# A change to a kernel

A Trainium2 kernel in raw Bass. Each change is traced through the code before it is run; then its result is given, and at the end why.

## The inputs

From the reference program:

~~~python
kernel_name = 'mk_conv_preact_d1_conv_nchw1024_r2_cbe761'
_drawn_inputs = setup_inputs
def setup_inputs(seed: int=0):
    np.random.seed(seed)
    _w = jnp.asarray
    def _rec_inputs():
        import jax
        import jax.numpy as jnp
        _gk = jax.random.key(seed)
        x = -8.268e-05 + 0.9999 * jax.random.normal(jax.random.fold_in(_gk, 1), (32, 512, 28, 28), jnp.float32)
        return x
    x = _rec_inputs()
    def _L0_conv_setup():
        import jax, jax.numpy as jnp
        import numpy as np
        GROUPS = 4
        WEIGHT_LEVELS = 16
        ACT_LEVELS = 16
        BN_EPS = 1e-05
        def ste_round(v):
            return v + jax.lax.stop_gradient(jnp.round(v) - v)
        key = jax.random.key(seed)
        k_x, k_w = jax.random.split(key)
        B, C, H, W = (32, 512, 28, 28)
        Cg = C // GROUPS
        x = jax.random.normal(k_x, (B, C, H, W), dtype=jnp.float32)
        weight = jax.random.normal(k_w, (C, Cg), dtype=jnp.float32) * 0.05
        return {'x': x, 'weight': weight, 'lW': jnp.float32(-0.15), 'uW': jnp.float32(0.15), 'lA': jnp.float32(-2.0), 'uA': jnp.float32(2.0), 'gamma': jnp.ones((C,), jnp.float32), 'beta': jnp.zeros((C,), jnp.float32), 'running_mean': jnp.zeros((C,), jnp.float32), 'running_var': jnp.ones((C,), jnp.float32)}
    _L0_conv_all = _L0_conv_setup()
    _L0_conv_in = {k: v for k, v in _L0_conv_all.items() if k in ('weight', 'lW', 'uW', 'lA', 'uA', 'gamma', 'beta', 'running_mean', 'running_var')}
    del _L0_conv_all
    return {'x': x, 'L0_conv_weight': _L0_conv_in['weight'], 'L0_conv_lW': _L0_conv_in['lW'], 'L0_conv_uW': _L0_conv_in['uW'], 'L0_conv_lA': _L0_conv_in['lA'], 'L0_conv_uA': _L0_conv_in['uA'], 'L0_conv_gamma': _L0_conv_in['gamma'], 'L0_conv_beta': _L0_conv_in['beta'], 'L0_conv_running_mean': _L0_conv_in['running_mean'], 'L0_conv_running_var': _L0_conv_in['running_var']}
def setup_inputs(seed=0):
    import zlib
    import numpy as np
    out = dict(_drawn_inputs(seed))
    spreads = {'L0_conv_gamma': (1.0, 0.2),
     'L0_conv_beta': (0.0, 0.28),
     'L0_conv_running_mean': (0.0, 0.271),
     'L0_conv_running_var': (1.0, 0.2)}
    factors = {}
    for name, (base, spread) in spreads.items():
        noise = np.random.default_rng([zlib.crc32(name.encode()), seed]).standard_normal(out[name].shape)
        drawn = base * np.exp(spread * noise) if base else spread * noise
        out[name] = jnp.asarray(drawn.astype(out[name].dtype))
    for name, factor in factors.items():
        out[name] = (out[name] * factor).astype(out[name].dtype)
    return out
~~~

## The kernel

This version passes the check below. Lines that stand in the diff are not repeated here, as marked.

~~~python
from contextlib import ExitStack
import concourse.bass as bass
from concourse import mybir
ALU = mybir.AluOpType
ACT = mybir.ActivationFunctionType
AXIS = mybir.AxisListType
F32 = mybir.dt.float32
BF16 = mybir.dt.bfloat16
I16 = mybir.dt.int16
P = 128
CONV_GROUPS = 4
NORM_GROUPS = 32
NORM_EPS = 1e-5
BN_EPS = 1e-5
LEVELS = 16
TOP = float(LEVELS - 1)
RING = 12
# ... lines 18 to 29 stand in the diff
    B, C, H, W = x.shape
    G = CONV_GROUPS
    HW = H * W
    HALF = HW // 2
    PER_NORM = C // NORM_GROUPS
# ... lines 35 to 42 stand in the diff
        return 2 if n == 0 else 3
    def affine_on_act(n):
        return 2 if n >= B - HELPED else 0
    def y_pool_until(n):
        return sum(G - affine_on_act(i) for i in range(n + 1))
    def y_act_until(n):
        return sum(affine_on_act(i) for i in range(n + 1))
    def q_act_until(n):
        return sum(quant_on_act(i) for i in range(n + 1))
    def q_pool_until(n):
        return sum(G - quant_on_act(i) for i in range(n + 1))
    def squares_until(u):
        return sum(2 * (G - stats_on_dve(i)) for i in range(u + 1))
    def squares_before(n):
# ... lines 57 to 64 stand in the diff
        def ps(name, shape, dtype):
            return ctx.enter_context(nc.psum_tensor(name, shape, dtype))
        def sem(name):
            return ctx.enter_context(nc.semaphore(name))
        images = sb("images", [P, RING, G, HW], F32)
# ... lines 70 to 96 stand in the diff
        bounds = cols[:, 4]
        w_rng = sb("w_rng", [P, 2], F32)
        a_rng = sb("a_rng", [P, 2], F32)
        bn = sb("bn", [P, 5, G], F32)
        floor = sb("floor", [P, G], F32)
        eps = sb("eps", [P, 2], F32)
        early = sb("early", [P, 1], F32)
        ident = sb("ident", [P, P], F32)
        avg = sb("avg", [P, P], F32)
        avg_one = sb("avg_one", [P, P], F32)
        avg_n = sb("avg_n", [P, P], F32)
        prod = ps("prod", [P, SETS, 2, 512], F32)
        mean_ps = ps("mean_ps", [P, 512], F32)
# ... lines 110 to 119 stand in the diff
        consts_done = sem("consts_done")
        cols_turned = sem("cols_turned")
        cols_done = sem("cols_done")
        ranges_done = sem("ranges_done")
        floor_done = sem("floor_done")
        w_scaled = sem("w_scaled")
        w_turned = sem("w_turned")
        w_ready = sem("w_ready")
        prep_step = sem("prep_step")
        consts_step = sem("consts_step")
        bn_done = sem("bn_done")
        bn_summed = sem("bn_summed")
        summed = sem("summed")
        squared = sem("squared")
        mean_done = sem("mean_done")
        gmean_done = sem("gmean_done")
        dev_step = sem("dev_step")
        dev_done = sem("dev_done")
        var_done = sem("var_done")
        std_done = sem("std_done")
        rough_done = sem("rough_done")
        coef_step = sem("coef_step")
        coef_done = sem("coef_done")
        q_act = sem("q_act")
        q_pool = sem("q_pool")
        capped = sem("capped")
        multiplied = sem("multiplied")
        y_pool = sem("y_pool")
        y_act = sem("y_act")
        final = sem("final")
# ... lines 150 to 184 stand in the diff
            act.dma_start(limit_row[:], limits).then_inc(limits_in, DMA)
# ... lines 186 to 192 stand in the diff
                if first or n < SINGLE:
# ... lines 194 to 237 stand in the diff
            def image_sums(n):
                for g in range(stats_on_dve(n // 2), G):
                    take_sum(n, g)
            def image_squares(n):
                for g in range(stats_on_dve(n // 2), G):
                    take_squares(n, g)
            def image_stats(n):
                image_sums(n)
                image_squares(n)
# ... lines 247 to 264 stand in the diff
                        image_sums(m)
                    if u < PAIRS:
                        deviation(u)
                    if m < B:
                        image_squares(m)
                    for g in range(G - affine_on_act(n + 1), G):
                        affine(n + 1, g)
                else:
                    for g in range(G - affine_on_act(n + 1), G):
                        affine(n + 1, g)
# ... lines 275 to 281 stand in the diff
            step = [0]
            def chained(ins):
                step[0] += 1
                ins.then_inc(consts_step, 1)
                pool.wait_ge(consts_step, step[0])
            nc.gpsimd.memset(eps[:, 0:1], NORM_EPS)
            nc.gpsimd.memset(eps[:, 1:2], 0.5 * NORM_EPS).then_inc(eps_done, 1)
            nc.gpsimd.memset(three_halves[:], 1.5)
            nc.gpsimd.memset(one_row[:], 1.0)
            nc.gpsimd.memset(coef_add[:, 0, 0], 0.0)
            nc.gpsimd.memset(coef_add[:, 0, 1], 1.0)
            nc.gpsimd.memset(coef_mul[:, 0, 1:2], 1.0)
            nc.gpsimd.memset(coef_mul[:, 1, 1:2], -1.0)
            nc.gpsimd.memset(minus_half[:], -0.5)
            nc.gpsimd.memset(ident[:], 0.0)
# ... lines 297 to 310 stand in the diff
            nc.gpsimd.tensor_scalar(bn[:, 3], bn[:, 2], 1.0 / (TOP * TOP), None, ALU.mult)
            chained(nc.gpsimd.tensor_tensor(bn[:, 4], bn[:, 2], cols[:, 2], ALU.mult))
            nc.gpsimd.tensor_tensor(floor[:], bn[:, 4], cols[:, 1], ALU.subtract).then_inc(floor_done, 1)
# ... lines 314 to 333 stand in the diff
                pool.wait_ge(coef_step, LINKS * u + k)
            def coefficients(u):
                par = u % 2
                pool.wait_ge(rough_done, u + 1)
                if u >= 2:
# ... lines 339 to 358 stand in the diff
                                        ALU.add).then_inc(y_pool, 1)
            def quantise(n):
                u, j = n // 2, n % 2
                if j == 0:
# ... lines 363 to 369 stand in the diff
                                            ALU.add).then_inc(q_pool, 1)
            deviations(0)
            pool.wait_ge(ranges_done, 1)
            coefficients(0)
            quantise(0)
            for n in range(-1, B - 1):
                mine = G - affine_on_act(n + 1)
                if n % 2 == 0 and (n + 2) // 2 < PAIRS:
                    coefficients((n + 2) // 2)
                for g in range(mine):
                    affine(n + 1, g)
                    if n % 2 and g == 0 and (n + 3) // 2 < PAIRS:
                        deviations((n + 3) // 2)
                if n + 2 < B:
                    quantise(n + 2)
        @block.vector
        def _(dve):
            step = [0]
            def chained(ins):
                step[0] += 1
                ins.then_inc(prep_step, 1)
                dve.wait_ge(prep_step, step[0])
            def half_stats(n, g, h):
                u, j = n // 2, n % 2
                if h == 0 and (g == 0 or n < SINGLE):
                    wait_image(dve, n, g)
                if (j, g, h) == (0, 0, 0) and u >= 2:
                    dve.wait_ge(dev_done, u - 1)
                two = stats[:, u % 2, j, g, 2 * h:2 * h + 2].rearrange("p s k -> p (s k)")
                nc.vector.bn_stats(two, images[:, n % RING, g, h * HALF:(h + 1) * HALF]).then_inc(bn_done, 1)
# ... lines 400 to 409 stand in the diff
                dve.wait_ge(q_act, q_act_until(n))
# ... lines 411 to 419 stand in the diff
            def image_stats(n):
                for g in range(stats_on_dve(n // 2)):
                    for h in range(2):
                        half_stats(n, g, h)
            def rough_rstd(u):
                dve.wait_ge(std_done, u + 1)
                nc.vector.reciprocal(rough[:], std[:]).then_inc(rough_done, 1)
# ... lines 427 to 434 stand in the diff
            chained(nc.vector.reciprocal(a_rng[:, 1:2], a_rng[:, 0:1]))
            nc.vector.tensor_scalar(coef_mul[:, 0, 0:1], a_rng[:, 1:2], TOP, None, ALU.mult)
            nc.vector.tensor_scalar(coef_mul[:, 1, 0:1], a_rng[:, 1:2], -TOP, None, ALU.mult)
            nc.vector.tensor_scalar(coef_add[:, 1, 0], a_rng[:, 1:2].to_broadcast([P, 2 * G]), bounds[:, 2:3], -TOP,
# ... lines 439 to 460 stand in the diff
            group_stats(2, 2)
            image_stats(3)
            sum_stats(1)
            cap(0)
            image_stats(4)
            for n in range(B):
                m = n + AHEAD
                finish(n, 0)
                finish(n, 1)
                if n == 0:
                    rough_rstd(1)
# ... lines 472 to 484 stand in the diff
                    rough_rstd((n + 3) // 2)
# ... lines 486 to 547 stand in the diff
            pe.wait_ge(w_ready, 1)
# ... lines 549 to 563 stand in the diff
    import numpy as np
    import concourse.bacc as bacc
    from concourse.bass_utils import run_bass_kernel_spmd
    nc = bacc.Bacc("TRN2", target_bir_lowering=False, num_devices=1)
    arrays = {
        "in_x": np.ascontiguousarray(inputs["x"]),
        "in_weight": np.ascontiguousarray(inputs["L0_conv_weight"]),
        "in_limits": np.stack([np.asarray(inputs[n]).reshape(1) for n in _LIMITS], axis=1),
        "in_channel_params": np.stack([np.asarray(inputs[n]) for n in _CHANNEL_PARAMS]),
    }
    args = [nc.dram_tensor(n, a.shape, mybir.dt.from_np(a.dtype), kind="ExternalInput").ap() for n, a in arrays.items()]
    args.append(nc.dram_tensor("out", arrays["in_x"].shape, F32, kind="ExternalOutput").ap())
    fused_norm_quantised_conv(nc, *args)
    result = run_bass_kernel_spmd(nc, [arrays], core_ids=[0])
    return result.results[0]["out"]
~~~

## The check

Each version is built for the chip and then run in the instruction-level simulator with its race detector on. The run must end, and the outputs must be finite and agree with the reference within bounds. A version can fail by a data race, a semaphore race, a deadlock, NaN or inf, wrong values, a read of memory that it has not written, or a refusal by the build. The simulator fills memory that was never written with NaN and refuses most reads of bytes that still belong to an earlier tile.

## Change 1, to the kernel above

~~~diff
--- before.py
+++ after.py
@@ -18,12 +18,12 @@
 PARTS = 3
 AHEAD = 5
 SINGLE = 2
-HELPED = 4
+HELPED = 3
 ACT_STORES = 30
 SETS = 3
-PSUM_SET = ((0, 2, 1, 2), (0, 1, 2, 1))
-SET_LAST_USED = (4, 3, 3, 2)
-BODY = 4
+PSUM_SET = ((0, 1, 2, 0), (1, 2, 0, 1))
+ORDER = (0, 2, 1, 3)
+BODY = 2
 SUBSETS = 4
 DMA = 16
 def fused_norm_quantised_conv(nc, x, weight, limits, channel_params, out):
@@ -35,8 +35,15 @@
     COUNT = HW // SUBSETS
     PAIRS = B // 2
     assert C == G * P and B % 2 == 0 and HALF <= nc.vector.BN_STATS_FMAX and HALF % 2 == 0
-    x_v = x.rearrange("b (g p) h w -> b p g (h w)", p=P)
-    out_v = out.rearrange("b (g p) h w -> b p g (h w)", p=P)
+    HP = P // 2
+    LOW, HIGH = slice(0, HP), slice(HP, P)
+    GROUPS = ((LOW, slice(0, G, G - 1)), (HIGH, slice(1, G - 1)))
+    def by_pairs(t):
+        return t.rearrange("b (g i t) h w -> b g i (t h w)", g=G, t=2)
+    x_v, out_v = by_pairs(x), by_pairs(out)
+    w_v = weight.rearrange("(g i t) c -> g i (t c)", g=G, t=2)
+    def pairs_of(tile):
+        return tile.rearrange("p (y t) f -> p y (t f)", t=2)
     def stats_on_dve(u):
         return 3 if u < 2 else 2
     def quant_on_act(n):
@@ -57,8 +64,8 @@
         return sum(G - stats_on_dve(i // 2) for i in range(n))
     def halves_until(u):
         return sum(4 * stats_on_dve(i) for i in range(u + 1))
-    def output_group(g):
-        return (g + G - 1) % G
+    def first_on_act(n):
+        return G - quant_on_act(n)
     with ExitStack() as ctx:
         def sb(name, shape, dtype):
             return ctx.enter_context(nc.sbuf_tensor(name, shape, dtype))
@@ -70,27 +77,31 @@
         levels = sb("levels", [P, 2, G, HW], I16)
         codes = sb("codes", [P, 2, G, HW], BF16)
         stats = sb("stats", [P, 2, 2, G, SUBSETS, 3], F32)
-        sums = sb("sums", [P, 2, 2, 2, G], F32)
+        sums = sb("sums", [P, 2, 2, G], F32)
         unused = sb("unused", [P, 2, HW], BF16)
-        gmean = sb("gmean", [P, 2, 2, G], F32)
+        gmean = sb("gmean", [P, 2, 2, 2], F32)
         dev = sb("dev", [P, 2, G, SUBSETS], F32)
-        dev2 = sb("dev2", [P, 2, G, SUBSETS], F32)
-        half_var = sb("half_var", [P, 2 * G], F32)
-        std = sb("std", [P, 2, G], F32)
-        rough = sb("rough", [P, 2, G], F32)
-        newt = sb("newt", [P, 3, 2 * G], F32)
-        three_halves = sb("three_halves", [P, 2 * G], F32)
+        dev2 = sb("dev2", [P, 2 * G, SUBSETS], F32)
+        dev2_half = sb("dev2_half", [P, 2 * G, SUBSETS // 2], F32)
+        dev2_sum = sb("dev2_sum", [P, 2, G], F32)
+        half_var = sb("half_var", [P, G], F32)
+        std = sb("std", [P, G], F32)
+        rough = sb("rough", [P, G], F32)
+        newt = sb("newt", [P, 3, G], F32)
+        three_halves = sb("three_halves", [P, G], F32)
         minus_half = sb("minus_half", [P, G], F32)
-        norm = sb("norm", [P, 2, 2 * G], F32)
-        scaled = sb("scaled", [P, 2, 2, 2 * G], F32)
+        norm = sb("norm", [P, 2, G], F32)
+        scaled = sb("scaled", [P, 2, 2, G], F32)
         coef = sb("coef", [P, 2, 2, 2, 2 * G], F32)
         coef_mul = sb("coef_mul", [P, 2, 2], F32)
         coef_add = sb("coef_add", [P, 2, 2, 2 * G], F32)
         w_raw = sb("w_raw", [P, G, P], F32)
         w_lev = sb("w_lev", [P, G, P], I16)
         w_rest = sb("w_rest", [P, G, P], F32)
-        w_t = sb("w_t", [P, PARTS, G, P], BF16)
+        w_t = sb("w_t", [P, PARTS, 2, 2, P], BF16)
+        w_sorted = w_raw[:].rearrange("p g (s y i) -> p (g s y i)", s=2, y=2).rearrange("p (t s y i) -> p t s y i", t=2, s=2, y=2)
         rows = sb("rows", [4 * G, P], F32)
+        rows_twice = sb("rows_twice", [4 * G, 2, 2, HP], F32)
         limit_row = sb("limit_row", [1, 4], F32)
         one_row = sb("one_row", [1, P], F32)
         cols = sb("cols", [P, 5, G], F32)
@@ -110,10 +121,12 @@
         var_ps = ps("var_ps", [P, 512], F32)
         prep_ps = prod[:, 0, 0].rearrange("p (g o) -> p g o", g=G)
         cols_ps = prod[:, 1, 0]
-        first_loaded = [[sem(f"first_loaded{n}_{g}") for g in range(G)] for n in range(SINGLE)]
+        w_parts = w_t[:].rearrange("p n t s o -> p n (t s) o")
+        first_loaded = [[sem(f"first_loaded{n}_{y}") for y in range(2)] for n in range(SINGLE)]
         x_loaded = [sem(f"x_loaded{j}") for j in range(RING)]
         stored = [sem(f"stored{j}") for j in range(RING)]
         rows_in = sem("rows_in")
+        rows_ready = sem("rows_ready")
         limits_in = sem("limits_in")
         weights_in = sem("weights_in")
         eps_done = sem("eps_done")
@@ -150,35 +163,46 @@
         block = ctx.enter_context(nc.Block())
         def wait_image(engine, n, g):
             if n < SINGLE:
-                engine.wait_ge(first_loaded[n][g], DMA)
+                engine.wait_ge(first_loaded[n][g // 2], 2 * DMA)
             else:
-                engine.wait_ge(x_loaded[n % RING], DMA * (n // RING + (1 if n % RING >= SINGLE else 0)))
+                engine.wait_ge(x_loaded[n % RING], 2 * DMA * (n // RING + (1 if n % RING >= SINGLE else 0)))
+        def store_image(engine, n):
+            engine.wait_ge(final, G * n + G)
+            for part, groups in GROUPS:
+                engine.dma_start(out_v[n, groups].rearrange("y i f -> i y f"),
+                                 pairs_of(images[part, n % RING])).then_inc(stored[n % RING], DMA)
         @block.sync
         def _(sync):
             for n in range(SINGLE):
-                for g in (0, G - 1, 1, 2):
-                    sync.dma_start(images[:, n, g], x_v[n][:, g]).then_inc(first_loaded[n][g], DMA)
+                for y in range(2):
+                    for part, groups in GROUPS:
+                        sync.dma_start(pairs_of(images[part, n])[:, y],
+                                       x_v[n, groups][y]).then_inc(first_loaded[n][y], DMA)
                 if n == 0:
-                    sync.dma_start(w_raw[:], weight.rearrange("(g o) i -> o g i", o=P)).then_inc(weights_in, DMA)
+                    for part, groups in GROUPS:
+                        sync.dma_start(pairs_of(w_raw[part]),
+                                       w_v[groups].rearrange("y i f -> i y f")).then_inc(weights_in, DMA)
             def load(n):
                 j = n % RING
                 if n >= RING:
-                    sync.wait_ge(stored[j], DMA * (n // RING))
-                sync.dma_start(images[:, j], x_v[n]).then_inc(x_loaded[j], DMA)
-            def store(n):
-                sync.wait_ge(final, G * n + G)
-                sync.dma_start(out_v[n], images[:, n % RING]).then_inc(stored[n % RING], DMA)
+                    sync.wait_ge(stored[j], 2 * DMA * (n // RING))
+                for part, groups in GROUPS:
+                    sync.dma_start(pairs_of(images[part, j]),
+                                   x_v[n, groups].rearrange("y i f -> i y f")).then_inc(x_loaded[j], DMA)
             for n in range(SINGLE, B):
                 load(n)
             for n in range(ACT_STORES, B - 1):
-                store(n)
-            for g in range(G):
-                o = output_group(g)
-                sync.wait_ge(final, G * (B - 1) + g + 1)
-                sync.dma_start(out_v[B - 1][:, o], images[:, (B - 1) % RING, o]).then_inc(stored[(B - 1) % RING], DMA)
+                store_image(sync, n)
+            j = (B - 1) % RING
+            for k in range(G):
+                y, t = ORDER[k] // 2, ORDER[k] % 2
+                sync.wait_ge(final, G * (B - 1) + k + 1)
+                for part, groups in GROUPS:
+                    sync.dma_start(out_v[B - 1, groups][y][:, t * HW:(t + 1) * HW],
+                                   images[part, j, ORDER[k]]).then_inc(stored[j], DMA)
             for j in range(RING):
                 stores = len(range(j, B, RING)) + (G - 1 if j == (B - 1) % RING else 0)
-                sync.wait_ge(stored[j], DMA * stores)
+                sync.wait_ge(stored[j], 2 * DMA * stores)
         @block.scalar
         def _(act):
             act.dma_start(rows[:], channel_params.rearrange("k (g p) -> (k g) p", p=P)).then_inc(rows_in, DMA)
@@ -186,7 +210,11 @@
             act.wait_ge(eps_done, 1)
             nc.scalar.activation(early[:], eps[:, 0:1], ACT.Sqrt, bias=eps[:, 1:2])
             act.wait_ge(cols_turned, 1)
-            nc.scalar.activation(cols[:], cols_ps[:, 0:5 * G], ACT.Identity).then_inc(cols_done, 1)
+            nc.scalar.activation(cols[:, 4], cols_ps[:, 8 * G:9 * G], ACT.Identity).then_inc(cols_done, 1)
+            for part, groups in GROUPS:
+                turned = cols_ps[part, 0:8 * G].rearrange("p (t k g) -> p k g t", t=2, k=4)
+                nc.scalar.activation(cols[part, 0:4].rearrange("p k (y t) -> p k y t", t=2), turned[:, :, groups],
+                                     ACT.Identity).then_inc(cols_done, 1)
             def take_sum(n, g):
                 u, j = n // 2, n % 2
                 first = g == stats_on_dve(u)
@@ -194,44 +222,45 @@
                     wait_image(act, n, g)
                 if first and n:
                     act.wait_ge(squared, squares_before(n))
-                if first and j == 0 and u >= 2:
-                    act.wait_ge(dev_done, u - 1)
-                    act.wait_ge(var_done, u - 1)
+                if first and j == 0 and u >= 1:
+                    act.wait_ge(dev_done, u)
                 nc.scalar.activation(unused[:, g % 2], images[:, n % RING, g], ACT.Identity, scale=1.0 / HW,
-                                     accum_out=sums[:, u % 2, 0, j, g:g + 1]).then_inc(summed, 1)
+                                     accum_out=sums[:, 0, j, g:g + 1]).then_inc(summed, 1)
             def take_squares(n, g):
                 u, j = n // 2, n % 2
                 act.wait_ge(summed, squares_before(n) + g - stats_on_dve(u) + 1)
+                if g == stats_on_dve(u) and j == 0 and u >= 1:
+                    act.wait_ge(var_done, u)
                 nc.scalar.activation(unused[:, g % 2], images[:, n % RING, g], ACT.Square, scale=-1.0,
-                                     bias=sums[:, u % 2, 0, j, g:g + 1],
-                                     accum_out=sums[:, u % 2, 1, j, g:g + 1]).then_inc(squared, 1)
+                                     bias=sums[:, 0, j, g:g + 1],
+                                     accum_out=sums[:, 1, j, g:g + 1]).then_inc(squared, 1)
             def copy_mean(u):
                 act.wait_ge(mean_done, u + 1)
                 if u >= 2:
                     act.wait_ge(coef_done, u - 1)
-                nc.scalar.activation(gmean[:, u % 2], mean_ps[:, 0:2 * G], ACT.Identity).then_inc(gmean_done, 1)
+                nc.scalar.activation(gmean[:, u % 2], mean_ps[:, 0:G], ACT.Identity).then_inc(gmean_done, 1)
             def deviation(u):
                 act.wait_ge(var_done, u + 1)
                 if u >= 1:
                     act.wait_ge(coef_done, u)
-                nc.scalar.activation(half_var[:], var_ps[:, 0:2 * G], ACT.Identity, bias=eps[:, 1:2], scale=0.5)
-                nc.scalar.activation(std[:], var_ps[:, 0:2 * G], ACT.Sqrt, bias=eps[:, 0:1]).then_inc(std_done, 1)
+                nc.scalar.activation(half_var[:], var_ps[:, 0:G], ACT.Identity, bias=eps[:, 1:2], scale=0.5)
+                nc.scalar.activation(std[:], var_ps[:, 0:G], ACT.Sqrt, bias=eps[:, 0:1]).then_inc(std_done, 1)
             def store(n):
                 if 0 <= n < ACT_STORES:
-                    act.wait_ge(final, G * n + G)
-                    act.dma_start(out_v[n], images[:, n % RING]).then_inc(stored[n % RING], DMA)
+                    store_image(act, n)
             def quantise(n, g):
                 u, j = n // 2, n % 2
-                if g == 0 and j == 0:
+                first = g == first_on_act(n)
+                if first and j == 0:
                     act.wait_ge(coef_done, u + 1)
-                if g == 0 and n >= 2:
+                if first and n >= 2:
                     act.wait_ge(capped, n - 1)
                 nc.scalar.activation(levels[:, n % 2, g], images[:, n % RING, g], ACT.Relu,
                                      bias=coef[:, u % 2, 1, 0, G * j + g:G * j + g + 1],
                                      scale=coef[:, u % 2, 0, 0, G * j + g:G * j + g + 1]).then_inc(q_act, 1)
             def affine(n, g):
-                u, j, o = n // 2, n % 2, output_group(g)
-                act.wait_ge(q_act, q_act_until(n - 1) + o + 1)
+                u, j, o = n // 2, n % 2, ORDER[g]
+                act.wait_ge(q_act, q_act_until(n - 1) + o - first_on_act(n) + 1)
                 here = images[:, n % RING, o]
                 nc.scalar.activation(here, here, ACT.Identity, bias=coef[:, u % 2, 1, 1, G * j + o:G * j + o + 1],
                                      scale=coef[:, u % 2, 0, 1, G * j + o:G * j + o + 1]).then_inc(y_act, 1)
@@ -247,18 +276,19 @@
             image_stats(0)
             image_stats(1)
             copy_mean(0)
-            image_stats(2)
+            image_sums(2)
             deviation(0)
+            image_squares(2)
             image_stats(3)
-            for g in range(quant_on_act(0)):
+            for g in range(first_on_act(0), G):
                 quantise(0, g)
             for n in range(-1, B - 1):
                 m = n + AHEAD
                 if n % 2:
                     u = (n + 3) // 2
-                    for g in range(quant_on_act(n + 2) if n + 2 < B else 0):
+                    for g in range(first_on_act(n + 2), G if n + 2 < B else 0):
                         quantise(n + 2, g)
-                        if g == 0 and u < PAIRS:
+                        if g == first_on_act(n + 2) and u < PAIRS:
                             copy_mean(u)
                     store(n - 1)
                     if m < B:
@@ -275,7 +305,7 @@
                     if m < B:
                         image_stats(m)
                     store(n - 1)
-                    for g in range(quant_on_act(n + 2) if n + 2 < B else 0):
+                    for g in range(first_on_act(n + 2), G if n + 2 < B else 0):
                         quantise(n + 2, g)
         @block.gpsimd
         def _(pool):
@@ -297,14 +327,15 @@
             chained(nc.gpsimd.memset(avg_one[:], 1.0 / PER_NORM))
             nc.gpsimd.affine_select(out=ident[:], in_=ident[:], compare_op=ALU.not_equal, fill=1.0, base=0,
                                     pattern=[[-1, P]], channel_multiplier=1)
-            blocks = avg_one[:].rearrange("p (b c) -> p b c", c=PER_NORM)
+            SPAN = PER_NORM // 2
+            blocks = avg_one[:].rearrange("p (b c) -> p b c", c=SPAN)
             chained(nc.gpsimd.affine_select(out=blocks, in_=blocks, compare_op=ALU.is_ge, fill=0.0, base=0,
-                                            pattern=[[-PER_NORM, P // PER_NORM], [0, PER_NORM]], channel_multiplier=1))
-            chained(nc.gpsimd.affine_select(out=blocks, in_=blocks, compare_op=ALU.is_ge, fill=0.0, base=PER_NORM - 1,
-                                            pattern=[[PER_NORM, P // PER_NORM], [0, PER_NORM]], channel_multiplier=-1))
+                                            pattern=[[-SPAN, P // SPAN], [0, SPAN]], channel_multiplier=1))
+            chained(nc.gpsimd.affine_select(out=blocks, in_=blocks, compare_op=ALU.is_ge, fill=0.0, base=SPAN - 1,
+                                            pattern=[[SPAN, P // SPAN], [0, SPAN]], channel_multiplier=-1))
             nc.gpsimd.tensor_scalar(avg[:], avg_one[:], 1.0 / SUBSETS, None, ALU.mult)
             nc.gpsimd.tensor_scalar(avg_n[:], avg_one[:], 1.0 / HW, None, ALU.mult).then_inc(consts_done, 1)
-            pool.wait_ge(cols_done, 1)
+            pool.wait_ge(cols_done, 3)
             chained(nc.gpsimd.tensor_scalar(bn[:, 0], cols[:, 3], BN_EPS, None, ALU.add))
             chained(nc.gpsimd.tensor_tensor(bn[:, 1], bn[:, 0], minus_half[:], ALU.pow))
             chained(nc.gpsimd.tensor_tensor(bn[:, 2], bn[:, 1], cols[:, 0], ALU.mult))
@@ -314,20 +345,27 @@
             nc.gpsimd.tensor_tensor(coef_add[:, 1, 1].rearrange("p (j g) -> p j g", j=2),
                                     cols[:, 1].unsqueeze(1).to_broadcast([P, 2, G]),
                                     bn[:, 4].unsqueeze(1).to_broadcast([P, 2, G]), ALU.subtract)
+            FOLDS = 3
+            def folded(u, k, ins):
+                ins.then_inc(dev_step, 1)
+                pool.wait_ge(dev_step, FOLDS * u + k)
             def deviations(u):
                 k, par = stats_on_dve(u), u % 2
                 pool.wait_ge(gmean_done, u + 1)
                 if u >= 1:
                     pool.wait_ge(var_done, u)
-                mean = gmean[:, par].unsqueeze(3)
-                nc.gpsimd.tensor_tensor(dev[:, :, 0:k], stats[:, par, :, 0:k, :, 1],
-                                        mean[:, :, 0:k].to_broadcast([P, 2, k, SUBSETS]), ALU.subtract)
-                own = sums[:, par, 0].unsqueeze(3)
-                nc.gpsimd.tensor_tensor(dev[:, :, k:G], own[:, :, k:G].to_broadcast([P, 2, G - k, SUBSETS]),
-                                        mean[:, :, k:G].to_broadcast([P, 2, G - k, SUBSETS]),
-                                        ALU.subtract).then_inc(dev_step, 1)
-                pool.wait_ge(dev_step, u + 1)
-                nc.gpsimd.tensor_tensor(dev2[:], dev[:], dev[:], ALU.mult).then_inc(dev_done, 1)
+                def mean(y, slots):
+                    return gmean[:, par, :, y:y + 1].unsqueeze(3).to_broadcast([P, 2, slots, SUBSETS])
+                nc.gpsimd.tensor_tensor(dev[:, :, 0:2], stats[:, par, :, 0:2, :, 1], mean(0, 2), ALU.subtract)
+                if k > 2:
+                    nc.gpsimd.tensor_tensor(dev[:, :, 2:k], stats[:, par, :, 2:k, :, 1], mean(1, k - 2), ALU.subtract)
+                own = sums[:, 0, :, k:G].unsqueeze(3).to_broadcast([P, 2, G - k, SUBSETS])
+                folded(u, 1, nc.gpsimd.tensor_tensor(dev[:, :, k:G], own, mean(1, G - k), ALU.subtract))
+                dev_ = dev[:].rearrange("p j g s -> p (j g) s")
+                folded(u, 2, nc.gpsimd.tensor_tensor(dev2[:], dev_, dev_, ALU.mult))
+                folded(u, 3, nc.gpsimd.tensor_tensor(dev2_half[:], dev2[:, :, 0:2], dev2[:, :, 2:4], ALU.add))
+                nc.gpsimd.tensor_tensor(dev2_sum[:].rearrange("p j g -> p (j g)"), dev2_half[:, :, 0], dev2_half[:, :, 1],
+                                        ALU.add).then_inc(dev_done, 1)
             LINKS = 6
             def linked(u, k, ins):
                 ins.then_inc(coef_step, 1)
@@ -339,20 +377,23 @@
                     pool.wait_ge(q_act, q_act_until(2 * u - 3))
                     if y_act_until(2 * u - 3):
                         pool.wait_ge(y_act, y_act_until(2 * u - 3))
-                rough_ = rough[:].rearrange("p j g -> p (j g)")
+                rough_ = rough[:]
                 linked(u, 1, nc.gpsimd.tensor_tensor(newt[:, 0], rough_, rough_, ALU.mult))
                 linked(u, 2, nc.gpsimd.tensor_tensor(newt[:, 1], newt[:, 0], half_var[:], ALU.mult))
                 linked(u, 3, nc.gpsimd.tensor_tensor(newt[:, 2], three_halves[:], newt[:, 1], ALU.subtract))
                 linked(u, 4, nc.gpsimd.tensor_tensor(norm[:, 0], newt[:, 2], rough_, ALU.mult))
                 linked(u, 5, nc.gpsimd.tensor_tensor(norm[:, 1], gmean[:, par].rearrange("p j g -> p (j g)"), norm[:, 0],
                                                      ALU.mult))
-                linked(u, 6, nc.gpsimd.tensor_tensor(scaled[:], norm[:].unsqueeze(2).to_broadcast([P, 2, 2, 2 * G]),
-                                                     coef_mul[:].unsqueeze(3).to_broadcast([P, 2, 2, 2 * G]), ALU.mult))
-                nc.gpsimd.tensor_tensor(coef[:, par], scaled[:], coef_add[:], ALU.add).then_inc(coef_done, 1)
+                linked(u, 6, nc.gpsimd.tensor_tensor(scaled[:], norm[:].unsqueeze(2).to_broadcast([P, 2, 2, G]),
+                                                     coef_mul[:].unsqueeze(3).to_broadcast([P, 2, 2, G]), ALU.mult))
+                both = scaled[:].rearrange("p a b c -> p (a b c)").unsqueeze(2).to_broadcast([P, 4 * G, 2])
+                nc.gpsimd.tensor_tensor(coef[:, par].rearrange("p a b (c t) -> p (a b c) t", t=2), both,
+                                        coef_add[:].rearrange("p a b (c t) -> p (a b c) t", t=2),
+                                        ALU.add).then_inc(coef_done, 1)
             def affine(n, g):
-                u, j, o = n // 2, n % 2, output_group(g)
-                if o < quant_on_act(n):
-                    pool.wait_ge(q_act, (q_act_until(n - 1) if n else 0) + o + 1)
+                u, j, o = n // 2, n % 2, ORDER[g]
+                if o >= first_on_act(n):
+                    pool.wait_ge(q_act, (q_act_until(n - 1) if n else 0) + o - first_on_act(n) + 1)
                 here = images[:, n % RING, o]
                 nc.gpsimd.tensor_scalar(here, here, coef[:, u % 2, 0, 1, G * j + o:G * j + o + 1],
                                         coef[:, u % 2, 1, 1, G * j + o:G * j + o + 1], ALU.mult,
@@ -363,7 +404,7 @@
                     pool.wait_ge(coef_done, u + 1)
                 if n >= 2:
                     pool.wait_ge(capped, n - 1)
-                for g in range(quant_on_act(n), G):
+                for g in range(first_on_act(n)):
                     nc.gpsimd.tensor_scalar(levels[:, n % 2, g], images[:, n % RING, g],
                                             coef[:, u % 2, 0, 0, G * j + g:G * j + g + 1],
                                             coef[:, u % 2, 1, 0, G * j + g:G * j + g + 1], ALU.mult,
@@ -400,10 +441,10 @@
             def sum_stats(u):
                 k, par = stats_on_dve(u), u % 2
                 dve.wait_ge(bn_done, halves_until(u))
-                if u >= 2:
-                    dve.wait_ge(var_done, u - 1)
+                if u >= 1:
+                    dve.wait_ge(var_done, u)
                 for what in range(2):
-                    done = nc.vector.tensor_reduce(sums[:, par, what, :, 0:k], stats[:, par, :, 0:k, :, what + 1],
+                    done = nc.vector.tensor_reduce(sums[:, what, :, 0:k], stats[:, par, :, 0:k, :, what + 1],
                                                    AXIS.X, ALU.add)
                 done.then_inc(bn_summed, 1)
             def cap(n):
@@ -411,9 +452,9 @@
                 dve.wait_ge(q_pool, q_pool_until(n))
                 nc.vector.tensor_scalar(codes[:, n % 2], levels[:, n % 2], 0.0, TOP, ALU.max, ALU.min).then_inc(capped, 1)
             def finish(n, g):
-                o = output_group(g)
-                k = G * n + g
-                dve.wait_ge(multiplied, k + 1)
+                o = ORDER[g]
+                if g % 2 == 0:
+                    dve.wait_ge(multiplied, 2 * n + g // 2 + 1)
                 two = images[:, n % RING, o].rearrange("p (h f) -> p h f", h=2)
                 nc.vector.scalar_tensor_tensor(out=two, in0=prod[:, PSUM_SET[n % 2][g], :, 0:HALF], scalar=floor[:, o:o + 1],
                                                in1=two, op0=ALU.max, op1=ALU.add).then_inc(final, 1)
@@ -427,8 +468,11 @@
             def group_stats(n, g):
                 half_stats(n, g, 0)
                 half_stats(n, g, 1)
+            dve.wait_ge(rows_in, DMA)
+            nc.vector.tensor_copy(rows_twice[:], rows[:].rearrange("r (i t) -> r t i", t=2).unsqueeze(2)
+                                  .to_broadcast([4 * G, 2, 2, HP])).then_inc(rows_ready, 1)
             group_stats(0, 0)
-            dve.wait_ge(cols_done, 1)
+            dve.wait_ge(cols_done, 3)
             nc.vector.tensor_tensor(w_rng[:, 0:1], bounds[:, 1:2], bounds[:, 0:1], ALU.subtract)
             chained(nc.vector.tensor_tensor(a_rng[:, 0:1], bounds[:, 3:4], bounds[:, 2:3], ALU.subtract))
             nc.vector.reciprocal(w_rng[:, 1:2], w_rng[:, 0:1])
@@ -439,22 +483,23 @@
                                     ALU.mult, ALU.mult).then_inc(ranges_done, 1)
             group_stats(0, 1)
             group_stats(0, 2)
-            dve.wait_ge(weights_in, DMA)
+            dve.wait_ge(weights_in, 2 * DMA)
             chained(nc.vector.tensor_scalar(w_rest[:], w_raw[:], bounds[:, 0:1], w_rng[:, 1:2], ALU.subtract, ALU.mult))
             chained(nc.vector.tensor_scalar(w_rest[:], w_rest[:], 0.0, 1.0, ALU.max, ALU.min))
             chained(nc.vector.tensor_scalar(w_lev[:], w_rest[:], TOP, None, ALU.mult))
             chained(nc.vector.tensor_scalar(w_rest[:], w_lev[:], 2.0, -TOP, ALU.mult, ALU.add))
             dve.wait_ge(floor_done, 1)
             for g in range(G):
-                done = nc.vector.tensor_scalar(w_raw[:, g], w_rest[:, g], bn[:, 3, g:g + 1], None, ALU.mult)
+                done = nc.vector.tensor_scalar(w_sorted[:, g % 2, :, 1 - g // 2], w_rest[:, g].rearrange("p (i s) -> p s i", s=2),
+                                               bn[:, 3, g:g + 1], None, ALU.mult)
             done.then_inc(w_scaled, 1)
             image_stats(1)
             sum_stats(0)
             dve.wait_ge(w_turned, 1)
-            chained(nc.vector.tensor_copy(w_t[:, 0], prep_ps))
-            chained(nc.vector.tensor_tensor(w_rest[:], prep_ps, w_t[:, 0], ALU.subtract))
-            chained(nc.vector.tensor_copy(w_t[:, 1], w_rest[:]))
-            nc.vector.tensor_tensor(w_t[:, 2], w_rest[:], w_t[:, 1], ALU.subtract).then_inc(w_ready, 1)
+            chained(nc.vector.tensor_copy(w_parts[:, 0], prep_ps))
+            chained(nc.vector.tensor_tensor(w_rest[:], prep_ps, w_parts[:, 0], ALU.subtract))
+            chained(nc.vector.tensor_copy(w_parts[:, 1], w_rest[:]))
+            nc.vector.tensor_tensor(w_parts[:, 2], w_rest[:], w_parts[:, 1], ALU.subtract).then_inc(w_ready, 1)
             group_stats(2, 0)
             group_stats(2, 1)
             rough_rstd(0)
@@ -472,13 +517,10 @@
                 if n + 1 < B:
                     cap(n + 1)
                 finish(n, 2)
-                if m < B:
-                    half_stats(m, 0, 0)
                 finish(n, 3)
                 if m < B:
-                    half_stats(m, 0, 1)
-                    half_stats(m, 1, 0)
-                    half_stats(m, 1, 1)
+                    group_stats(m, 0)
+                    group_stats(m, 1)
                     if m % 2 == 1:
                         sum_stats(m // 2)
                 if n % 2 == 1 and (n + 3) // 2 < PAIRS:
@@ -486,62 +528,73 @@
         @block.tensor
         def _(pe):
             pe.wait_ge(consts_done, 1)
-            pe.wait_ge(rows_in, DMA)
-            nc.tensor.transpose(cols_ps[:, 0:4 * G], rows[:], ident[0:4 * G, 0:4 * G])
+            pe.wait_ge(rows_ready, 1)
+            for t in range(2):
+                nc.tensor.transpose(cols_ps[:, 4 * G * t:4 * G * (t + 1)], rows_twice[:, t].rearrange("r d i -> r (d i)"),
+                                    ident[0:4 * G, 0:4 * G])
             pe.wait_ge(limits_in, DMA)
-            nc.tensor.matmul(cols_ps[:, 4 * G:5 * G], one_row[:], limit_row[:], start=True,
+            nc.tensor.matmul(cols_ps[:, 8 * G:9 * G], one_row[:], limit_row[:], start=True,
                              stop=True).then_inc(cols_turned, 1)
-            def average_means(t, v):
-                k, par = stats_on_dve(v), v % 2
-                u = BODY // 2 * t + v
+            def average_means(trip, v):
+                k, u = stats_on_dve(v), trip + v
                 pe.wait_ge(bn_summed, u + 1)
-                pe.wait_ge(squared, squares_until(v) + t * (squares_until(v + BODY // 2) - squares_until(v)))
+                pe.wait_ge(squared, squares_until(v) + trip * (squares_until(v + 1) - squares_until(v)))
                 if v >= 1:
                     pe.wait_ge(gmean_done, u)
+                mean = mean_ps[:, 0:G].rearrange("p (j y) -> p j y", y=2)
+                for y in range(2):
+                    for t in range(2):
+                        q = 2 * y + t
+                        done = nc.tensor.matmul(mean[:, :, y], avg[:] if q < k else avg_one[:], sums[:, 0, :, q],
+                                                start=(t == 0), stop=(t == 1))
+                done.then_inc(mean_done, 1)
+            def average_deviations(trip, v):
+                u = trip + v
+                pe.wait_ge(dev_done, u + 1)
+                if v >= 1:
                     pe.wait_ge(std_done, u)
-                mean = mean_ps[:, 0:2 * G].rearrange("p (j g) -> p j g", g=G)
-                nc.tensor.matmul(mean[:, :, 0:k], avg[:], sums[:, par, 0, :, 0:k], start=True, stop=True)
-                nc.tensor.matmul(mean[:, :, k:G], avg_one[:], sums[:, par, 0, :, k:G], start=True,
-                                 stop=True).then_inc(mean_done, 1)
-                nc.tensor.matmul(var_ps[:, 0:2 * G], avg_n[:], sums[:, par, 1], start=True, stop=False)
-            def average_deviations(t, v):
-                pe.wait_ge(dev_done, BODY // 2 * t + v + 1)
-                var = var_ps[:, 0:2 * G].rearrange("p (j g) -> p j g", g=G)
-                for s in range(SUBSETS):
-                    done = nc.tensor.matmul(var, avg[:], dev2[:, :, :, s], start=False, stop=(s == SUBSETS - 1))
+                var = var_ps[:, 0:G].rearrange("p (j y) -> p j y", y=2)
+                for t in range(2):
+                    squares = sums[:, 1].rearrange("p j (y t) -> p j y t", t=2)
+                    spread = dev2_sum[:].rearrange("p j (y t) -> p j y t", t=2)
+                    nc.tensor.matmul(var, avg_n[:], squares[:, :, :, t], start=(t == 0), stop=False)
+                    done = nc.tensor.matmul(var, avg[:], spread[:, :, :, t], start=False, stop=(t == 1))
                 done.then_inc(var_done, 1)
-            def wait_affine(n, i, g):
+            def wait_affines(n, i, t):
                 if i < B - HELPED:
-                    pe.wait_ge(y_pool, G * n + g + 1)
-                elif g < G - affine_on_act(i):
-                    pe.wait_ge(y_pool, y_pool_until(i - 1) + g + 1)
+                    pe.wait_ge(y_pool, G * n + 2 * t + 2)
+                elif t == 0:
+                    pe.wait_ge(y_pool, y_pool_until(i - 1) + 2)
                 else:
-                    pe.wait_ge(y_act, y_act_until(i - 1) + g - (G - affine_on_act(i)) + 1)
-            def multiply(t, i, g):
-                n = BODY * t + i
-                if g == 0:
+                    pe.wait_ge(y_act, y_act_until(i))
+            def multiply(trip, i, t):
+                n, sets = BODY * trip + i, PSUM_SET[i % 2][2 * t:2 * t + 2]
+                if t == 0:
                     pe.wait_ge(capped, n + 1)
-                if G * i + g >= SET_LAST_USED[g]:
-                    pe.wait_ge(final, G * n + g - SET_LAST_USED[g] + 1)
+                if i > 0 or t == 1:
+                    pe.wait_ge(final, G * n + 1 if t == 1 else G * n - i % 2)
                 for part in range(PARTS):
-                    for h in range(2):
-                        if (part, h) == (PARTS - 1, 1):
-                            wait_affine(n, i, g)
-                        done = nc.tensor.matmul(prod[:, PSUM_SET[i % 2][g], h, 0:HALF], w_t[:, part, output_group(g)],
-                                                codes[:, i % 2, g, h * HALF:(h + 1) * HALF],
-                                                start=(part == 0), stop=(part == PARTS - 1))
+                    for s in range(2):
+                        for h in range(2):
+                            if (part, s, h) == (PARTS - 1, 1, 1):
+                                wait_affines(n, i, t)
+                            for y, inputs in ((0, HIGH), (1, LOW)):
+                                for c, outputs in enumerate((LOW, HIGH)):
+                                    done = nc.tensor.matmul(prod[outputs, sets[y], h, 0:HALF], w_t[inputs, part, t, s, outputs],
+                                                            codes[inputs, i % 2, 2 * c + s, h * HALF:(h + 1) * HALF],
+                                                            start=(part == 0 and s == 0), stop=(part == PARTS - 1 and s == 1))
                 done.then_inc(multiplied, 1)
-            def image_products(t, i, more):
+            def image_products(trip, i, more):
                 if more and i % 2 == 0:
-                    average_deviations(t, (i + 2) // 2)
-                for g in range(G - 1):
-                    multiply(t, i, g)
+                    average_deviations(trip, (i + 2) // 2)
+                multiply(trip, i, 0)
                 if more and i % 2 == 1:
-                    average_means(t, (i + 3) // 2)
-                multiply(t, i, G - 1)
+                    average_means(trip, (i + 3) // 2)
+                multiply(trip, i, 1)
             pe.wait_ge(w_scaled, 1)
-            for g in range(G):
-                turned = nc.tensor.transpose(prep_ps[:, g], w_raw[:, g], ident[:])
+            for t in range(2):
+                for s in range(2):
+                    turned = nc.tensor.transpose(prep_ps[:, 2 * t + s], w_sorted[:, t, s].rearrange("p y i -> p (y i)"), ident[:])
             turned.then_inc(w_turned, 1)
             average_means(0, 0)
             average_deviations(0, 0)
@@ -549,15 +602,14 @@
             average_means(0, 1)
             multiply(0, 0, 0)
             average_deviations(0, 1)
-            for g in range(1, G):
-                multiply(0, 0, g)
-            chained_images = B - 8
+            multiply(0, 0, 1)
+            chained_images = B - 4
             assert chained_images % BODY == 0 and chained_images < B - HELPED
-            with pe.Fori(0, chained_images // BODY) as t:
+            for trip in range(chained_images // BODY):
                 for i in range(1, 1 + BODY):
-                    image_products(t, i, True)
+                    image_products(trip, i, True)
             for n in range(1 + chained_images, B):
-                image_products(0, n, (n + 2) // 2 < PAIRS if n % 2 == 0 else (n + 3) // 2 < PAIRS)
+                image_products(0, n, False)
 _LIMITS = ["L0_conv_lW", "L0_conv_uW", "L0_conv_lA", "L0_conv_uA"]
 _CHANNEL_PARAMS = ["L0_conv_gamma", "L0_conv_beta", "L0_conv_running_mean", "L0_conv_running_var"]
 def kernel(**inputs):
~~~

### Trace

1. Hunks in order.
 - Constants: `HELPED` 3, `BODY` 2, new `PSUM_SET`, `ORDER` replaces `output_group`.
 - Layout: channel 128g+2i+t sits at slot 2y+t; partitions 0-63 hold groups 0,3 and 64-127 hold groups 1,2.
 - Tiles: `sums` loses its pair parity; `gmean`, `std`, `rough`, `newt`, `norm`, `scaled` shrink; `dev2_half`, `dev2_sum`, `rows_twice`, `w_sorted` are new.
 - Semaphores: whole-image loads and stores become two DMAs (32 per image); `cols_done` reaches 3; `rows_ready` is new; `dev_step` takes 3 per pair.
 - ACT: columns in three writes, statistics waits changed, quantising now the last slots.
 - Pool: 8-partition blocks, folded deviations, expanded coefficients.
 - DVE: `w_sorted` written, `finish` waits once per pair of outputs.
 - PE: 64x64 matmuls, `Fori` replaced by a Python loop.

2. Does the conv still pair the right channels? The old code multiplied code group g into output group g-1, so output o needs input o+1 mod 4. New: `for y, inputs in ((0, HIGH), (1, LOW))`, reading `codes[inputs, i % 2, 2 * c + s, ...]`.
 - y=0, LOW output is group 0; it reads HIGH slots 0,1, group 1.
 - y=0, HIGH output is 1; it reads HIGH slots 2,3, group 2.
 - y=1, LOW output is 3; it reads LOW slots 0,1, group 0.
 - y=1, HIGH output is 2; it reads LOW slots 2,3, group 3.
 All four match.

3. Are the weights on the same partitions? `w_sorted[:, g % 2, :, 1 - g // 2]` puts y=0 in the second half of the 128 columns. The transpose of `w_sorted[:, t, s]` therefore leaves y=0 on partitions 64-127, where `w_t[HIGH, part, t, s, outputs]` reads, and y=1 on 0-63. Input 2i+s comes from "p (i s) -> p s i". The overwrite of `w_raw` follows the chained read into `w_rest`. It agrees.

4. PSUM. `prod` is 6 banks, plus `mean_ps` and `var_ps`: 8. Even images finish sets 0,1,2,0; odd ones 1,2,0,1. `final, G * n + 1 if t == 1 else G * n - i % 2`:
 - n=1, t=0 wants sets 1,2: image 0 frees them at final 3, and the wait is 3.
 - n=1, t=1 wants sets 0,1: set 0 at 4, set 1 at 5; wait 5.
 - n=2, t=0 wants 0,1: freed at 7 and 8; wait 8.
 - n=2, t=1 wants 2,0: set 0 at 9; wait 9.
 - n=31 gives 123 and 125 by the same formula, since trip is 0 and i is 31.
 No bank is written early.

5. Do different row tiles meet in one bank? The Trainium skill's PSUM page warns that different row tiles may not write one bank at once, while column tiles may. Within a `multiply`, `sets[0]` takes only HIGH rows and `sets[1]` only LOW rows, in different banks. Reuse of a set by the other row tile lies behind the `final` wait. `start=(part == 0 and s == 0)` opens each bank half once; LOW and HIGH outputs occupy separate quadrants, so neither start clears the other's bits. Closed.

6. Single-buffered `sums`. For pair u, `take_sum` waits `dev_done, u`. That means Pool has read `sums[:, 0]` of u-1, and through `gmean_done` PE has too. `take_squares` waits `var_done, u`, after PE read `sums[:, 1]`. DVE's `sum_stats` waits `var_done, u`, which covers both. Column 2 passes from DVE (u=1) to ACT (u=2): the waits dev_done 2 and var_done 2 come after every u=1 access. `average_deviations` no longer waits on `squared` itself, but `average_means` of the same pair did, on the same queue.

7. Do those waits cycle at startup? ACT: stats 0 and 1, `copy_mean(0)`, `image_sums(2)` needing dev_done 1. Pool's first act after constants is `deviations(0)`, needing gmean_done 1. PE runs `average_means(0,0)` then `average_deviations(0,0)`, so var_done 1 lets `deviation(0)` and `image_squares(2)` go. DVE `sum_stats(1)` needs var_done 1. PE `average_means(0,1)` precedes multiply; Pool issues `affine(0,0)`, `deviations(1)` after ACT's `copy_mean(1)`, then the rest. `multiply(0,0,0)` needs y_pool 2, then `average_deviations(0,1)` needs dev_done 2. DVE's `rough_rstd(1)` needs std_done 2, before which PE needs no second `multiply`. It drains.

8. Middle, n odd: PE means for u=(n+3)/2 need squares through image n+4, done by ACT in loop n-1; `copy_mean(u)` comes after a quantise needing capped n+1, given by DVE in iteration n-1. `deviation(u)` needs var_done u+1 from PE's image n+1, behind final 4n+1, which DVE gives. `rough_rstd(u)` comes after DVE's last finish of n. No cycle.

9. Last trips. `chained_images` is 28: 14 trips, images 1-28. At trip 13, i=1 forms means of pair 15 and i=2 its deviations; 29-31 need none. squared target: 8+4*trip, 60 at trip 13, and 2+2+14*4=60. `wait_affines` switches at i=29, as `affine_on_act` does. ACT's affine takes ORDER[2:4], slots 1 and 3, with q_act offsets 1 and 3. Stores on j=7: two whole images and four slots, each doubled: 12*16, matching 2*16*(3+3).

10. Statistics values. A 16-channel norm group is 8 partitions by two slots; `SPAN` 8 with weight 1/16 and the two `t` matmuls sum it. `q < k` selects `avg` for subset sums and `avg_one` for ACT means. Each y restarts the bank's bits only after the other y is complete. ACT slots repeat the deviation over 4 subsets, matching avg's extra 1/4. `coef` index (j y) t gives G*j+slot, used by both quantise and affine.

11. Parameters. `rows_twice` is written by DVE after `rows_in`, and PE waits `rows_ready`. Both partition halves receive channel 2i+t of all groups, and `turned[:, :, groups]` selects two. Limits sit at columns 32-35. Readers wait `cols_done, 3`. No unwritten read appears.

12. Affine in place: slots at or above `first_on_act(n)` wait on q_act, slot 2 of image 0 at 1. `dev2_sum` is rewritten only after `var_done, u`. New operands start at partition 0 or 64, and Pool touches only SBUF.

13. Weighing: no fault was met. The riskiest access is the single-buffered `sums[:, 1]`, closed by `act.wait_ge(var_done, u)` in `take_squares` and `dve.wait_ge(var_done, u)`. The remaining doubt is builder acceptance of the 64x64 operands. The forecast is a pass.

Verdict before the run: it passes the check (chance of passing: 83 in 100).

### Result

The version passed the check. It also gave the right result on a Trainium2 chip.

## Why change 1 passed

A near version failed with a data race:

~~~text
PsumBankConflict: PSUM bank conflict (core 0): Activation READ(mean_ps) and the earlier PE WRITE(mean_ps) both use PSUM bank 6, partitions 0-31, and nothing orders them: the earlier instruction is PE instruction #20 and engine Activation is only synchronized with PE instructions through #19.
Prior Instruction I-2167 :  PE Matmult wait:S[capped]>=1 out=[dt.float32@mean_ps_set+256:[[512, 128], [1, 1]]] in=[dt.bfloat16@w_t_set:[[1536, 128], [1, 1]], dt.bfloat16@w_t_set:[[1536, 128], [1, 128]]] start_tensor_calc=True stop_tensor_calc=True tile_size=(128, 128) tile_position=(0, 0) 
[cut]
~~~

From that version to this one:

~~~diff
--- before.py
+++ after.py
@@ -561,6 +561,4 @@
                     done = nc.tensor.matmul(var, avg[:], spread[:, :, :, t], start=False, stop=(t == 1))
                 done.then_inc(var_done, 1)
-            def after_wait():
-                nc.tensor.matmul(mean_ps[:, 256:257], w_t[:, 0, 0, 0], w_t[:, 0, 0, 0, 0:1], start=True, stop=True)
             def wait_affines(n, i, t):
                 if i < B - HELPED:
@@ -576,5 +574,4 @@
                 if i > 0 or t == 1:
                     pe.wait_ge(final, G * n + 1 if t == 1 else G * n - i % 2)
-                after_wait()
                 for part in range(PARTS):
                     for s in range(2):
@@ -582,5 +579,4 @@
                             if (part, s, h) == (PARTS - 1, 1, 1):
                                 wait_affines(n, i, t)
-                                after_wait()
                             for y, inputs in ((0, HIGH), (1, LOW)):
                                 for c, outputs in enumerate((LOW, HIGH)):
@@ -610,5 +606,5 @@
             chained_images = B - 4
             assert chained_images % BODY == 0 and chained_images < B - HELPED
-            with pe.Fori(0, chained_images // BODY) as trip:
+            for trip in range(chained_images // BODY):
                 for i in range(1, 1 + BODY):
                     image_products(trip, i, True)
~~~

The weak place is the one-bank `mean_ps`, which PE overwrites for each pair while ACT copies it out. The code orders both ways. `copy_mean` issues `act.wait_ge(mean_done, u + 1)`, and `mean_done` rises only on the last matmul of `average_means`. The next pair's writes stand behind `pe.wait_ge(gmean_done, u)`, raised by ACT's copy. No other printed line writes `mean_ps`.

The near version broke that. `after_wait()` wrote `mean_ps[:, 256:257]` inside `multiply`, with no wait on `gmean_done` and after the `mean_done` increment. Counting PE instructions gives 2 transposes, 1 limits matmul, 4 weight transposes, 4 means, 4 deviations, 4 means: 19. Number 20 is the first `after_wait`, carrying `capped>=1`, as the message prints. ACT was synchronised through 19, so its reader is likely `copy_mean(1)`; the message names only the engine and `mean_ps`.

The rule comes from the message and the Trainium skill's PSUM page: two engines may not touch one bank and quadrant unordered, whatever the columns. Column 256 is disjoint from the columns 0 to 3 that ACT reads, so only the shared bank matters. How that version would behave on a chip: not run.

The trace in hindsight. The forecast was right. Steps 4, 5, 6 and 7 carried it: `prod` reuse by `final`, the row tiles kept in separate banks, `sums` by `dev_done` and `var_done`, and a startup that drains. The `mean_ps` handshake was met only in passing, in step 6's "through `gmean_done` PE has too", and never tested as a bank conflict.

Step 6 is false in "`average_deviations` no longer waits on `squared` itself": it had no wait on `squared` before the change either, only one on `dev_done`; the read of the squares moved into it from `average_means`. The conclusion there stands.

The pass and the chip result settle step 13's "builder acceptance of the 64x64 operands".

To carry over. When a matmul is added to a rewritten PE loop, check which PSUM bank it writes and whether existing waits order it both ways against the other engine's reads of that bank, the one before it and the one after it, even at columns nobody reads.
